# A change to a kernel

A Trainium2 kernel in Tile. Each change is traced through the code before it is run; then its result is given, and at the end why.

## The inputs

From the reference program:

~~~python
kernel_name = 'mk_seq_preln_d1_jaxref_r8_56d71a'
_drawn_inputs = setup_inputs
def setup_inputs(seed: int=0):
    np.random.seed(seed)
    _w = jnp.asarray
    def _L0_attn_setup():
        import math
        import jax, jax.numpy as jnp
        import numpy as np
        B, T, H = (2, 256, 128)
        NH, WINDOW = (16, 32)
        HD = H // NH
        key = jax.random.key(seed)
        ks = jax.random.split(key, 4)
        x = jax.random.normal(ks[0], (B, T, H), dtype=jnp.float32)
        W_qkv = jax.random.normal(ks[1], (H, 3 * H), dtype=jnp.float32) * (1.0 / math.sqrt(H))
        b_qkv = jnp.zeros((3 * H,), dtype=jnp.float32)
        W_out = jax.random.normal(ks[2], (H, H), dtype=jnp.float32) * (1.0 / math.sqrt(H))
        b_out = jnp.zeros((H,), dtype=jnp.float32)
        return {'x': x, 'W_qkv': W_qkv, 'b_qkv': b_qkv, 'W_out': W_out, 'b_out': b_out}
    _L0_attn_in = _L0_attn_setup()
    def _L0_ffn_setup():
        import jax, jax.numpy as jnp
        import numpy as np
        DIM = 128
        HID = 512
        E = 8
        TOPK = 2
        ALPHA = 2.0
        B, T = (1, 256)
        DOWN_SCALE = 0.01
        key = jax.random.key(seed)
        ks = jax.random.split(key, 8)
        s = 1.0 / np.sqrt(DIM)
        sh = 1.0 / np.sqrt(HID)
        return {'x': jax.random.normal(ks[0], (B, T, DIM), jnp.float32), 'w_router': jax.random.uniform(ks[1], (DIM, E), jnp.float32, -s, s), 'w_up': jax.random.uniform(ks[2], (E - 1, DIM, HID), jnp.float32, -s, s), 'w_gate': jax.random.uniform(ks[3], (E - 1, DIM, HID), jnp.float32, -s, s), 'w_down': jax.random.normal(ks[4], (E - 1, HID, DIM), jnp.float32) * DOWN_SCALE, 'ws_up': jax.random.uniform(ks[5], (DIM, HID), jnp.float32, -s, s), 'ws_gate': jax.random.uniform(ks[6], (DIM, HID), jnp.float32, -s, s), 'ws_down': jax.random.normal(ks[7], (HID, DIM), jnp.float32) * DOWN_SCALE}
    _L0_ffn_in = _L0_ffn_setup()
    _d = {'L0_attn_x': _L0_attn_in['x'], 'L0_attn_W_qkv': _L0_attn_in['W_qkv'], 'L0_attn_b_qkv': _L0_attn_in['b_qkv'], 'L0_attn_W_out': _L0_attn_in['W_out'], 'L0_attn_b_out': _L0_attn_in['b_out'], 'L0_ffn_w_router': _L0_ffn_in['w_router'], 'L0_ffn_w_up': _L0_ffn_in['w_up'], 'L0_ffn_w_gate': _L0_ffn_in['w_gate'], 'L0_ffn_w_down': _L0_ffn_in['w_down'], 'L0_ffn_ws_up': _L0_ffn_in['ws_up'], 'L0_ffn_ws_gate': _L0_ffn_in['ws_gate'], 'L0_ffn_ws_down': _L0_ffn_in['ws_down']}
    _x0 = _d['L0_attn_x']
    _d['L0_attn_x'] = jax.random.normal(jax.random.fold_in(jax.random.key(seed), 1), (8, 512, 128), dtype=_x0.dtype)
    del _x0
    return _d
def setup_inputs(seed=0):
    import zlib
    import numpy as np
    out = dict(_drawn_inputs(seed))
    spreads = {'L0_attn_b_qkv': (0.0, 0.1), 'L0_attn_b_out': (0.0, 0.1)}
    factors = {'L0_ffn_w_router': 3.015,
     'L0_ffn_w_up': 2.869,
     'L0_ffn_w_gate': 2.977,
     'L0_ffn_w_down': 2.875}
    for name, (base, spread) in spreads.items():
        noise = np.random.default_rng([zlib.crc32(name.encode()), seed]).standard_normal(out[name].shape)
        drawn = base * np.exp(spread * noise) if base else spread * noise
        out[name] = jnp.asarray(drawn.astype(out[name].dtype))
    for name, factor in factors.items():
        out[name] = (out[name] * factor).astype(out[name].dtype)
    return out
~~~

## The kernel

This version passes the check below.

~~~python
import math
from contextlib import ExitStack
import concourse.bass as bass
import concourse.tile as tile
from concourse import mybir
from concourse.bass import ds
from concourse.masks import make_identity
from concourse._compat import with_exitstack
F32 = mybir.dt.float32
F32R = mybir.dt.float32r
BF16 = mybir.dt.bfloat16
I32 = mybir.dt.int32
AF = mybir.ActivationFunctionType
ALU = mybir.AluOpType
AX = mybir.AxisListType
PSUM = bass.MemoryType.PSUM
DRAM = bass.MemoryType.DRAM
P = 128
NEG = -1.0e30
WARM = (10, 4, 6)
FILL = (1, 1, 0, 1, 1, 1, 1, 0, 2, 0, 1, 1, 0)
def attention(ctx, tc, ps, x, wpk_d, x2a, rows, x2nT, lg, ident, late_setup, filler, man):
    nc = tc.nc
    B, T, D = x.shape
    TH = 256
    HB = T // TH
    NT2 = TH // P
    NQ = TH // 32
    NH = B * HB
    NU = NH * 4
    KC = TH + 32
    SC = 1.0 / math.sqrt(8.0)
    with ExitStack() as c:
        w1 = c.enter_context(tc.tile_pool(name="a_w1", bufs=1))
        w2 = c.enter_context(tc.tile_pool(name="a_w2", bufs=2))
        w3 = c.enter_context(tc.tile_pool(name="a_w3", bufs=3))
        dp = c.enter_context(tc.tile_pool(name="a_dp", bufs=3, space=DRAM))
        dp1 = c.enter_context(tc.tile_pool(name="a_dp1", bufs=1, space=DRAM))
        st = {}
        nhalf = w1.tile([P, NT2], F32, name="nhalf")
        wpk = w1.tile([P, wpk_d.shape[1]], F32, name="wpk")
        wqkv, wout, bo, wr, bqk = (
            wpk[:, 0:384], wpk[:, 384:512], wpk[:, 512:640], wpk[:, 640:648], wpk[:, 648:651]
        )
        wqr = w1.tile([P, 2, 2 * P], F32R, name="wqr")
        qb_t = [w1.tile([P, 2, 4, 4, TH], BF16, name=f"qbd{i}") for i in range(2)]
        kb_t = [w1.tile([P, 2, 4, KC], BF16, name=f"kb{i}") for i in range(2)]
        vs_t = [w1.tile([P, NT2, 288], F32, name=f"vs{i}") for i in range(2)]
        v2_t = [w1.tile([P, NQ * 144 + 56], F32, name=f"v2{i}") for i in range(2)]
        vd_t = [dp1.tile([T + 32, 288], F32, name=f"vd{i}") for i in range(3)]
        mk = w1.tile([P, 160], BF16, name="mk")
        hm = w1.tile([P, 3, 4], F32, name="hm")
        im = w1.tile([P, P], BF16, name="im")
        q0 = [
            a.rearrange("p (h q n) -> p h q n", h=4, q=32)
            for a in (x2nT[:, 0:1024], rows.rearrange("p k c -> p (k c)")[:, 0:1024])
        ]
        k0 = x2nT[:, 1024 : 1024 + 4 * (T + 32)].rearrange("p (g t) -> p g t", g=4)
        def xslice(H):
            return x2a[:, NT2 * H : NT2 * H + NT2, :]
        def load_x(H):
            b, hf = divmod(H, HB)
            nc.sync.dma_start(xslice(H), x[b, TH * hf : TH * hf + TH].rearrange("(t p) d -> p t d", p=P))
        def ln_stats(src, H, tag, fast=False):
            st_ = w2.tile([P, NT2, 6], F32, tag=f"st{tag}", name=f"st{tag}_{H}")
            mv = w2.tile([P, NT2, 2], F32, tag=f"mv{tag}", name=f"mv{tag}_{H}")
            ve = w2.tile([P, NT2], F32, tag=f"ve{tag}", name=f"ve{tag}_{H}")
            rs = w2.tile([P, NT2], F32, tag=f"rs{tag}", name=f"rs{tag}_{H}")
            for t in range(NT2):
                nc.vector.bn_stats(st_[:, t, :], src[:, t])
            for t in range(NT2):
                nc.vector.bn_aggr(mv[:, t, :], st_[:, t, :])
            (nc.vector if fast else nc.gpsimd).tensor_scalar(ve, mv[:, :, 1], 1e-5, None, op0=ALU.add)
            nc.gpsimd.tensor_tensor(rs, ve, nhalf, op=ALU.pow)
            st["ln", tag, H] = mv, rs
        def ln_norm(src, dst, H, tag):
            mv, rs = st.pop(("ln", tag, H))
            for t in range(NT2):
                if t % 2 == 0 or H < 3:
                    nc.vector.tensor_scalar(
                        dst[:, t], src[:, t], mv[:, t, 0:1], rs[:, t : t + 1], op0=ALU.subtract, op1=ALU.mult
                    )
                    continue
                nm = w2.tile([P, 1], F32, tag=f"nm{tag}", name=f"nm{tag}_{H}")
                nc.vector.scalar_tensor_tensor(nm, mv[:, t, 0:1], -1.0, rs[:, t : t + 1], op0=ALU.mult, op1=ALU.mult)
                nc.scalar.activation(dst[:, t], src[:, t], AF.Identity, bias=nm, scale=rs[:, t : t + 1])
        def prep_n(H):
            xn = w2.tile([P, NT2, D], F32, tag="xn", name=f"xn{H}")
            ln_norm(xslice(H), xn, H, "a")
            st["xn", H] = xn
        def prep_b(H):
            xn = st.pop(("xn", H))
            pt = ps.tile([P, 512], F32, tag="m", bufs=2, name=f"pxT{H}")
            for t in range(NT2):
                nc.tensor.transpose(pt[:, P * t : P * t + P], xn[:, t], ident)
            xT = w2.tile([P, TH], F32, tag="xT", name=f"xT{H}")
            nc.scalar.copy(xT, pt[:, :TH])
            st["xT", H] = xT
            if H < 2:
                return
            if H > 2:
                xr = w2.tile([P, 2, TH], F32R, tag="xr", name=f"xr{H}")
                nc.scalar.copy(xr[:, 0], xT)
                nc.gpsimd.tensor_sub(xr[:, 1], xT, xr[:, 0].bitcast(F32))
                st["xr", H] = xr
            st["qk", H] = w2.tile([P, 2, 4, TH], BF16, tag="qk", name=f"qk{H}")
            st["d", H, 0] = dp.tile([2, P, 3, TH], BF16, tag="qd", name=f"qd{H}")
            if H % HB == 0:
                st["kd", H // HB] = dp.tile([2, P, 3, T], BF16, tag="kd", name=f"kd{H}")
            st["d", H, 1] = st["kd", H // HB][:, :, :, TH * (H % HB) : TH * (H % HB) + TH]
        def prep_c(H, w):
            pq = ps.tile([P, 512], F32, tag="m", bufs=2, name=f"pq{H}_{w}")[:, :TH]
            if H > 2:
                for k, (a, d) in enumerate(((0, 0), (1, 0), (0, 1))):
                    nc.tensor.matmul(
                        pq, wqr[:, a, P * w : P * w + P], st["xr", H][:, d], start=k == 0, stop=k == 2
                    )
            else:
                nc.tensor.matmul(pq, wqkv[:, P * w : P * w + P], st["xT", H], start=True, stop=True)
            p3 = st["qk", H][:, w]
            hi = p3[:, 2 * w]
            rm = w2.tile([P, TH], F32, tag="rm", name=f"rm{H}_{w}")
            ro = rm
            if w == 0:
                hi, ro, pq = (
                    hi.rearrange("p (q n) -> p n q", q=32),
                    rm.rearrange("p (q n) -> p n q", q=32),
                    pq.rearrange("p (n q) -> p n q", q=32),
                )
            nc.scalar.activation(hi, pq, AF.Identity, bias=bqk[:, w : w + 1])
            st["c", H, w] = (ro, pq, hi, rm)
        def prep_s(H, *ws, fast=False):
            r = []
            for w in ws:
                ro, pq, hi, rm = st.pop(("c", H, w))
                nc.vector.scalar_tensor_tensor(ro, pq, bqk[:, w : w + 1], hi, op0=ALU.add, op1=ALU.subtract)
                p3 = st["qk", H][:, w]
                h, h2, m, l = (p3[:, k] for k in ((0, 1, 2, 3), (2, 3, 1, 0))[w])
                (nc.scalar.copy if fast else nc.gpsimd.tensor_copy)(m, rm)
                r.append((rm, h, h2, m, l))
            for rm, h, h2, m, l in r:
                nc.vector.tensor_copy(h2, h)
            for rm, h, h2, m, l in r:
                (nc.vector if fast else nc.gpsimd).tensor_sub(l, rm, m)
        def write_qk(H, w):
            for k in (1, 0):
                o = k if w else 1 - k
                nc.sync.dma_start(st["d", H, w][k], st["qk", H][:, w, o : o + 3])
        def prep_d(H, copy=nc.scalar.copy):
            xT = st.pop(("xT", H))
            pv = ps.tile([P, 512], F32, tag="m", bufs=2, name=f"pv{H}")
            for t in range(NT2):
                nc.tensor.matmul(
                    pv[:, P * t : P * t + P], xT[:, P * t : P * t + P], wqkv[:, 2 * P : 3 * P],
                    start=True, stop=True,
                )
            for g2 in range(2):
                copy(
                    vs_t[H % 2].rearrange("p t (a gp b h e) -> p a b t gp h e", a=2, gp=2, b=2, e=9)[:, g2, g2][
                        :, :, :, :, 0:8
                    ],
                    pv[:, : P * NT2].rearrange("p (t gp b h e) -> p b t gp h e", t=NT2, gp=2, b=2, e=8)[:, g2],
                )
        def write_v(H):
            b, hf = divmod(H, HB)
            nc.sync.dma_start(
                vd_t[b % 3][32 + TH * hf : 32 + TH * hf + TH, :].rearrange("(t p) e -> p t e", p=P), vs_t[H % 2]
            )
        def load_k(H):
            b, hf = divmod(H, HB)
            src = st["kd", b].rearrange("c (g r) s t -> (r s) (c g) t", g=4)
            o = 0 if hf else 32
            nc.sync.dma_start(
                kb_t[H % 2][0:96].rearrange("p c g t -> p (c g) t")[:, :, o:KC],
                src[:, :, TH * hf + o - 32 : TH * hf + TH],
            )
        def load_q(H):
            qb = qb_t[H % 2]
            for h4 in range(4):
                nc.sync.dma_start(
                    qb[24 * h4 : 24 * h4 + 24].rearrange("p c g h t -> p (c g) h t")[:, :, h4, :],
                    st["d", H, 0].rearrange("c (g h d) s t -> h (d s) (c g) t", g=4, h=4)[h4],
                )
        def load_v(H):
            b, hf = divmod(H, HB)
            vd = vd_t[b % 3]
            for g2 in range(2):
                src = bass.AP(
                    tensor=vd.tensor,
                    offset=vd.offset + TH * hf * 288 + g2 * 144,
                    ap=[[288, 64], [32 * 288, NQ], [1, 144]],
                )
                nc.sync.dma_start(
                    v2_t[H % 2][64 * g2 : 64 * g2 + 64, : 144 * NQ].rearrange("p (n e) -> p n e", e=144), src
                )
        def scores(i):
            H, n = divmod(i, 4)
            qb, kb = qb_t[H % 2], kb_t[H % 2]
            psc = ps.tile([P, 2, 4, 64], F32, tag="s", bufs=2, name=f"ps{i}")
            st["ps", i] = psc
            if H < 2:
                for tq in (2 * n, 2 * n + 1):
                    o = psc[:, tq % 2]
                    k = TH * H + 32 * tq
                    nc.tensor.matmul(
                        o, im, mk[:, 0 if k else 96 :][:, 0:64].unsqueeze(1).broadcast_to([P, 4, 64]),
                        start=True, stop=False,
                    )
                    nc.tensor.matmul(
                        o, q0[H].rearrange("p h q n -> p n (h q)")[:, tq], k0[:, :, k : k + 64],
                        start=False, stop=True,
                    )
                return
            for j in range(2):
                tq = 2 * n + j
                for g in range(4):
                    for cc in range(2):
                        r = P if cc == j else 96
                        nc.tensor.matmul(
                            psc[:, j, g, :],
                            qb[0:r, cc, g].rearrange("p h (q n) -> p n (h q)", q=32)[:, tq],
                            kb[0:r, cc, g, 32 * tq : 32 * tq + 64],
                            start=cc == 0, stop=cc == 1,
                        )
        def softmax_a(i):
            pss = st.pop(("ps", i)).rearrange("p j g c -> p (j g) c")
            mx = w3.tile([P, 8], F32, tag="mx", name=f"mx{i}")
            nc.vector.tensor_reduce(mx, pss, axis=AX.X, op=ALU.max)
            st["mx", i] = pss, mx
        def softmax_s(i):
            pss, mx = st.pop(("mx", i))
            sm = w3.tile([P, 8, 64], F32, tag="sm", bufs=4, name=f"sm{i}")
            nc.vector.tensor_tensor(sm, pss, mx.unsqueeze(2).broadcast_to([P, 8, 64]), op=ALU.subtract)
            st["sm", i] = sm
        def softmax_b(i):
            pe = st.pop(("sm", i)).rearrange("p s c -> p (s c)")
            nc.scalar.activation(pe, pe, AF.Exp, scale=SC)
            st["pe", i] = pe
        def transp(i):
            pe = st.pop(("pe", i))
            ptp = ps.tile([P, 512], F32, tag="t", bufs=2, name=f"pt{i}")
            for k in range(4):
                nc.tensor.transpose(ptp[:, P * k : P * k + P], pe[:, P * k : P * k + P], ident)
            st["ptp", i] = ptp
        def transp_b(i):
            pT = w3.tile([P, 512], F32, tag="pT", name=f"pT{i}")
            nc.scalar.copy(pT, st.pop(("ptp", i)))
            st["pT", i] = pT
        def attv(i):
            H, n = divmod(i, 4)
            pT = st.pop(("pT", i))
            v2 = v2_t[H % 2]
            pa = ps.tile([P, 2, 2, P], F32, tag="v", bufs=1, name=f"pa{i}")
            for j in range(2):
                for gp in range(2):
                    k = 2 * j + gp
                    nc.tensor.matmul(
                        pa[:, j, gp],
                        pT[:, P * k : P * k + P],
                        v2[:, 144 * (2 * n + j) + 72 * gp : 144 * (2 * n + j) + 72 * gp + P],
                        start=True, stop=True,
                    )
            st["pa", i] = pa
        def attv_b(i):
            pa = st.pop(("pa", i))
            if i % 2 == 0:
                st["av", i // 2] = w3.tile([P, 2, 8, 9], F32, tag="av", name=f"av{i}")
            av = st["av", i // 2]
            for h4 in range(4):
                nc.scalar.copy(
                    av[32 * h4 : 32 * h4 + 32, i % 2].rearrange("p (a b) e -> p a b e", b=2),
                    pa[32 * h4 : 32 * h4 + 32, :, :, :72].rearrange("p j a (b h e) -> p (j a) b h e", b=2, e=9)[
                        :, :, :, h4
                    ],
                )
        def post_a(k):
            avs = st["av", k].rearrange("p u s e -> p (u s) e")
            rc = w3.tile([P, 16], F32, tag="rc", name=f"rc{k}")
            nc.vector.reciprocal(rc, avs[:, :, 8])
            ob = w3.tile([P, 128], F32, tag="ob", name=f"ob{k}")
            nc.gpsimd.tensor_tensor(
                ob.rearrange("p (s e) -> p s e", e=8), avs[:, :, 0:8],
                rc.unsqueeze(2).broadcast_to([P, 16, 8]), op=ALU.mult,
            )
            st["ob", k] = ob
        def post_b(k):
            oT = w3.tile([P, 128], F32, tag="oT", name=f"oT{k}")
            nc.vector.transpose(oT, st.pop(("ob", k)))
            st["oT", k] = oT
        def post_c(k):
            po = ps.tile([P, 512], F32, tag="o", bufs=1, name=f"po{k}")
            nc.tensor.matmul(po[:, :D], st.pop(("oT", k)), wout, start=True, stop=True)
            st["po", k] = po
        def post_d(k):
            nc.vector.tensor_add(x2a[:, k], x2a[:, k], st.pop(("po", k))[:, :D])
        def add_bo(H):
            nc.gpsimd.tensor_add(xslice(H), xslice(H), bo.unsqueeze(1).broadcast_to([P, NT2, D]))
        def rsl(H):
            return rows[:, NT2 * H : NT2 * H + NT2, 0:D]
        def router(H):
            pt = ps.tile([P, 512], F32, tag="o", bufs=1, name=f"pyT{H}")
            for t in range(NT2):
                nc.tensor.transpose(pt[:, P * t : P * t + P], rsl(H)[:, t], ident)
            nc.scalar.copy(x2nT[:, TH * H : TH * H + TH], pt[:, :TH])
        def router_b(H):
            pl = ps.tile([P, 512], F32, tag="o", bufs=1, name=f"pl{H}")
            for t in range(NT2):
                k = NT2 * H + t
                nc.tensor.matmul(pl[:, 8 * t : 8 * t + 8], x2nT[:, P * k : P * k + P], wr, start=True, stop=True)
            nc.scalar.copy(
                lg[:, NT2 * H : NT2 * H + NT2, :], pl[:, : 8 * NT2].rearrange("p (t e) -> p t e", e=8)
            )
        def setup_k(i):
            for cc in range(2):
                m = kb_t[i][96:128, cc]
                nc.vector.tensor_copy(
                    m[:, :, :TH].rearrange("p g (n q) -> p g n q", q=64),
                    mk[96:128, 32 * cc : 32 * cc + 64].unsqueeze(1).unsqueeze(1).broadcast_to([32, 4, TH // 64, 64]),
                )
                nc.vector.tensor_copy(
                    m[:, :, TH:KC], mk[96:128, 32 * cc : 32 * cc + 32].unsqueeze(1).broadcast_to([32, 4, 32])
                )
        def zero_q(i, cc):
            nc.gpsimd.memset(qb_t[i][0:96, cc].bitcast(F32), 0.0)
        def ones_v(i):
            for g2 in range(2):
                nc.gpsimd.memset(
                    vs_t[i].rearrange("p t (a gp b h e) -> p a b t gp h e", a=2, gp=2, b=2, e=9)[:, g2, g2][
                        :, :, :, :, 8:9
                    ],
                    1.0,
                )
        def direct_mm(H, w):
            p = ps.tile([P, 512], F32, tag="ttvo"[2 * H + w], bufs=2 - H, name=f"pq{H}_{w}")[:, :TH]
            nc.tensor.matmul(p, wqkv[:, P * w : P * w + P], st["xT", H], start=True, stop=True)
            st["p", H, w] = p
        def direct_q(H, o, n):
            pq = st["p", H, 0][:, o : o + n].rearrange("p (n q) -> p q n", q=32)
            for h in range(4):
                nc.scalar.activation(
                    q0[H][:, h, :, o // 32 : (o + n) // 32], pq, AF.Identity,
                    bias=hm[:, 1, h : h + 1], scale=hm[:, 0, h : h + 1],
                )
        def direct_k(H, o, n):
            k = 32 + TH * H + o
            nc.vector.scalar_tensor_tensor(
                k0[:, :, k : k + n], st["p", H, 1][:, o : o + n].unsqueeze(1).broadcast_to([P, 4, n]), bqk[:, 1:2],
                hm[:, 2].unsqueeze(2).broadcast_to([P, 4, n]), op0=ALU.add, op1=ALU.mult,
            )
        man1 = ExitStack()
        man1.enter_context(tc.manual_schedule())
        load_x(0)
        load_x(1)
        nc.sync.dma_start(wpk, wpk_d)
        nc.vector.memset(nhalf, -0.5)
        mkf = w1.tile([P, 64], F32, name="mkf")
        nc.vector.memset(mkf[96:128], 0.0)
        nc.vector.memset(vs_t[0], 0.0)
        nc.vector.memset(k0[:, :, 0:32], 0.0)
        def warm(n):
            st["warm"] = st.get("warm", 0) + 1
            pw = ps.tile([P, 512], F32, tag="o", bufs=1, name=f"warm{st['warm']}")
            for k in range(n):
                nc.tensor.matmul(
                    pw, nc.const_aps.tensor(1.0, [P, P], BF16), nc.const_aps.tensor(1.0, [P, 512], BF16),
                    start=True, stop=True,
                )
        warm(WARM[0])
        make_identity(nc, ident)
        prv, own = mkf[96:128, 0:32], mkf[96:128, 32:64]
        nc.gpsimd.affine_select(prv, prv, pattern=[[1, 32]], base=0, channel_multiplier=-1, compare_op=ALU.is_gt, fill=NEG)
        nc.gpsimd.affine_select(own, own, pattern=[[-1, 32]], base=0, channel_multiplier=1, compare_op=ALU.is_ge, fill=NEG)
        nc.scalar.copy(
            qb_t[0][96:128, 0, 0].rearrange("p h (q n) -> p h q n", q=32),
            ident[96:128, 96:128].unsqueeze(1).unsqueeze(3).broadcast_to([32, 4, 32, NQ]),
        )
        nc.scalar.copy(
            qb_t[0][0:96, 1].rearrange("p g h t -> p (g h t)").bitcast(F32), nc.const_aps.tensor(0.0, [96, 8 * TH], F32)
        )
        zero_q(0, 0)
        zr = k0[0:32, 0, 0:32].unsqueeze(1).broadcast_to([32, 9, 32])
        qi = qb_t[0][96:128, 0, 0].rearrange("p h t -> p (h t)").unsqueeze(1)
        nc.sync.dma_start(vd_t[0][0:32, :].rearrange("p (a b) -> p a b", b=32), zr)
        load_x(2)
        load_x(3)
        nc.sync.dma_start(
            qb_t[0][96:128].rearrange("p c g h t -> p (c g) (h t)")[:, 1:8], qi.broadcast_to([32, 7, 4 * TH])
        )
        nc.sync.dma_start(
            qb_t[1][96:128].rearrange("p c g h t -> p (c g) (h t)"), qi.broadcast_to([32, 8, 4 * TH])
        )
        for i in (1, 2):
            nc.sync.dma_start(vd_t[i][0:32, :].rearrange("p (a b) -> p a b", b=32), zr)
        nc.vector.tensor_reduce(
            hm[:, 0], ident.rearrange("p (g h d) -> p h g d", g=4, h=4), axis=AX.XY, op=ALU.add
        )
        nc.vector.memset(mk, 0.0)
        nc.vector.tensor_reduce(
            hm[:, 2], ident.rearrange("p (g h) -> p g h", g=4), axis=AX.X, op=ALU.add
        )
        nc.vector.tensor_copy(im.rearrange("p (h q) -> p h q", h=4), ident[:, 96:128].unsqueeze(1).broadcast_to([P, 4, 32]))
        nc.vector.tensor_copy(mk[96:128, 0:64], mkf[96:128])
        nc.vector.tensor_copy(mk[96:128, 64:96], prv)
        nc.vector.memset(mk[96:128, 96:128], NEG)
        nc.vector.tensor_copy(mk[96:128, 128:160], own)
        for v in v2_t:
            nc.vector.memset(v[:, NQ * 144 :], 0.0)
        nc.vector.memset(kb_t[0][0:96].rearrange("p c g t -> p (c g) t")[:, :, 0:32], 0.0)
        ln_stats(xslice(0), 0, "a", True)
        ln_stats(xslice(1), 1, "a", True)
        prep_n(0)
        prep_b(0)
        nc.vector.tensor_scalar(hm[:, 1], hm[:, 0], bqk[:, 0:1], None, op0=ALU.mult)
        prep_n(1)
        prep_b(1)
        ones_v(0)
        nc.gpsimd.memset(vs_t[1], 0.0)
        ones_v(1)
        setup_k(1)
        nc.sync.dma_start(kb_t[0][96:128], kb_t[1][96:128])
        ln_stats(xslice(2), 2, "a", True)
        direct_mm(0, 0)
        direct_mm(0, 1)
        direct_q(0, 0, P)
        direct_k(0, 0, P)
        prep_d(0, nc.vector.tensor_copy)
        write_v(0)
        direct_k(0, P, P)
        direct_q(0, P, P)
        load_v(0)
        bvb = w1.tile([P, P], F32, name="bvb")
        nc.gpsimd.tensor_copy(bvb, bqk[:, 2:3].broadcast_to([P, P]))
        def late_pro(i):
            if i == 0:
                direct_mm(1, 0)
                direct_mm(1, 1)
                prep_n(2)
                prep_d(1)
                write_v(1)
                zero_q(1, 0)
                zero_q(1, 1)
                direct_q(1, 0, TH)
            if i == 1:
                direct_k(1, 0, TH)
                pb = ps.tile([P, 512], F32, tag="o", bufs=1, name="pb")
                nc.tensor.matmul(pb[:, :D], bvb, wout, start=True, stop=True)
                nc.vector.tensor_add(bo, bo, pb[:, :D])
            if i == 2:
                nc.scalar.copy(wqr[:, 0], wqkv[:, 0 : 2 * P])
                nc.gpsimd.tensor_sub(wqr[:, 1], wqkv[:, 0 : 2 * P], wqr[:, 0].bitcast(F32))
                nc.vector.memset(kb_t[0][96:128, 0, :, 0:32], NEG)
        def ok(H):
            return 0 <= H < NH
        def even(i, d):
            return i >= d and (i - d) % 2 == 0 and (i - d) // 2 < 2 * NH
        for i in range(NU + len(FILL)):
            H, n = divmod(i, 4)
            if i == NU:
                man1.close()
                man.enter_context(tc.manual_schedule(engines={mybir.EngineType.PE}))
            if 0 <= i - 4 < NU:
                attv_b(i - 4)
            if 0 <= i - 1 < NU:
                softmax_b(i - 1)
            if i < NU:
                scores(i)
            if 0 <= i - 2 < NU:
                transp(i - 2)
                transp_b(i - 2)
            if even(i, 8):
                post_d((i - 8) // 2)
            tt = [(G, i - 4 * (G - 2) - (G == 2)) for G in range(max(2, H), min(NH, H + 5))]
            for G, o in tt:
                if o in (2, 3):
                    prep_s(G, 3 - o)
                if o == -8 and G > 3:
                    load_x(G)
                if o == -3:
                    ln_stats(xslice(G), G, "a")
            if n == 0 and ok(H - 3):
                ln_stats(xslice(H - 3), H - 3, "b")
            for G, o in tt:
                if o == 0:
                    prep_b(G)
                if o in (1, 2):
                    prep_c(G, 2 - o)
                if o == 3:
                    prep_d(G)
            if n == 2 and ok(H - 3):
                router(H - 3)
            if n == 0 and ok(H - 4):
                router_b(H - 4)
            for G, o in tt:
                if o == -1 and G > 2:
                    prep_n(G)
            if n == 1 and ok(H - 3):
                ln_norm(xslice(H - 3), rsl(H - 3), H - 3, "b")
            for G, o in tt:
                if o == 3:
                    write_qk(G, 1)
                if o == 4:
                    write_qk(G, 0)
                    write_v(G)
                    load_k(G)
                if o == 5:
                    load_q(G)
            if n == 3 and ok(H + 1):
                load_v(H + 1)
            if n == 1 + (i < 4) and ok(H):
                add_bo(H)
            if i < NU:
                softmax_a(i)
            late_pro(i)
            if even(i, 6):
                post_a((i - 6) // 2)
            if even(i, 7):
                post_b((i - 7) // 2)
            if i < NU:
                softmax_s(i)
            if 0 <= i - 3 < NU:
                attv(i - 3)
            if even(i, 7):
                post_c((i - 7) // 2)
            if i >= NU:
                filler(FILL[i - NU])
            if i >= 13 and i % 4 == 1:
                late_setup((i - 13) // 4)
SL = 256
HL = 128
SPL = range(3, 7)
RF = (4, 3)
LEFT = 1
EARLY = (8,)
def ffn(ctx, tc, ps, sh, x2a, rows, x2nT, lg, ident, xs_d, w_ug, w_down, out, NT, NH):
    nc = tc.nc
    D = 128
    NB = NT // P
    U32 = mybir.dt.uint32
    NE = w_ug.shape[0]
    NF = max((NT + (HL - 1) * (NE - j) - j) // SL for j in range(NE + 1))
    NS = NF + NE
    split, filler, sg_t, man, shs = sh
    with ExitStack() as c:
        w1 = c.enter_context(tc.tile_pool(name="b_w1", bufs=1))
        w2 = c.enter_context(tc.tile_pool(name="b_w2", bufs=2))
        w3 = c.enter_context(tc.tile_pool(name="b_w3", bufs=3))
        w6 = c.enter_context(tc.tile_pool(name="b_w6", bufs=6))
        S3 = [P, NB, 8]
        k8 = w1.tile([P, 8], F32, name="k8")
        nc.gpsimd.iota(k8, pattern=[[-1, 8]], base=8, channel_multiplier=0, allow_small_or_imprecise_dtypes=True)
        sid = w1.tile([P, NS], F32, name="sid")
        for o, n in ((0, NF), (NF, NE)):
            nc.gpsimd.iota(
                sid[:, o : o + n], pattern=[[1, n]], base=0, channel_multiplier=0, allow_small_or_imprecise_dtypes=True
            )
        pid = w1.tile([P, 1], F32, name="pid")
        nc.gpsimd.iota(pid, pattern=[[0, 1]], base=0, channel_multiplier=1, allow_small_or_imprecise_dtypes=True)
        uo = w1.tile([P, 2, P], BF16, name="uo")
        uof = w1.tile([P, P], F32, name="uof")
        nc.vector.memset(uof, 1.0)
        nc.vector.tensor_copy(uo[:, 1], uof)
        nc.gpsimd.affine_select(uof, uof, pattern=[[1, P]], base=0, channel_multiplier=-1, compare_op=ALU.is_gt, fill=0.0)
        nc.vector.tensor_copy(uo[:, 0], uof)
        smk = w1.tile([P, 8, NB], F32, name="smk")
        nc.vector.memset(smk, 1.0)
        nc.vector.memset(smk[:, :, 0:1], 0.0)
        def t3(n):
            return w1.tile(S3, F32, name=n)
        mx = w1.tile([P, NB], F32, name="r_mx")
        nc.vector.tensor_reduce(mx, lg, axis=AX.X, op=ALU.max)
        oh = t3("r_oh")
        nc.vector.tensor_tensor(oh, lg, mx.unsqueeze(2).broadcast_to(S3), op=ALU.is_ge)
        nc.vector.tensor_tensor(oh, oh, k8.unsqueeze(1).broadcast_to(S3), op=ALU.mult)
        km = w1.tile([P, NB], F32, name="r_km")
        nc.vector.tensor_reduce(km, oh, axis=AX.X, op=ALU.max)
        nc.vector.tensor_tensor(oh, oh, km.unsqueeze(2).broadcast_to(S3), op=ALU.is_equal)
        ohb = w1.tile(S3, BF16, name="r_ohb")
        nc.vector.tensor_copy(ohb, oh)
        filler(RF[0])
        ex = t3("r_ex")
        nc.gpsimd.tensor_tensor(ex, lg, mx.unsqueeze(2).broadcast_to(S3), op=ALU.subtract)
        with tc.issue_after(shs["silu"].ins):
            nc.scalar.activation(ex.rearrange("p b e -> p (b e)"), ex.rearrange("p b e -> p (b e)"), AF.Exp)
        filler(RF[1])
        pr = ps.tile([P, 2, NB * 8], F32, tag="o", bufs=1, name="pr")
        for i in range(2):
            nc.tensor.matmul(
                pr[:, i], uo[:, i], ohb.rearrange("p b e -> p (b e)"), start=True, stop=True
            )
        tot = w1.tile([P, 8, NB], F32, name="r_tot")
        nc.vector.tensor_copy(tot, pr[:, 1].rearrange("p (b e) -> p e b", e=8))
        prt = w1.tile([P, 8, NB], F32, name="r_prt")
        nc.vector.tensor_tensor(prt, pr[:, 0].rearrange("p (b e) -> p e b", e=8), tot, op=ALU.subtract)
        inc = w1.tile([P, 8, NB], F32, name="r_inc")
        nc.vector.tensor_tensor_scan(
            inc.rearrange("p e b -> p (e b)"), smk.rearrange("p e b -> p (e b)"), tot.rearrange("p e b -> p (e b)"),
            0.0, op0=ALU.mult, op1=ALU.add,
        )
        one8 = w1.tile([P, 8], F32, name="r_one8")
        nc.vector.memset(one8, 1.0)
        def blocks(n, sc, of):
            i = w1.tile([P, 8], I32, name=f"r_{n}i")
            nc.vector.tensor_scalar(i, inc[:, :, NB - 1], sc, of, op0=ALU.mult, op1=ALU.add)
            f = w1.tile([P, 8], F32, name=f"r_{n}f")
            nc.vector.tensor_copy(f, i)
            return f
        def sums(n, f):
            u = w1.tile([P, 8], F32, name=f"r_{n}u")
            nc.vector.tensor_tensor_scan(u, one8, f, 0.0, op0=ALU.mult, op1=ALU.add)
            return u
        nc.vector.tensor_add(prt, prt, inc)
        hf = blocks("h", 1.0 / HL, 0.5 - 0.5 / HL)
        hu = sums("h", hf)
        base = w1.tile([P, 8], F32, name="r_base")
        nc.vector.tensor_sub(base, hu, hf)
        nc.vector.memset(base[:, 7:8], float(NH))
        ps3 = t3("r_ps3")
        nc.vector.scalar_tensor_tensor(
            ps3.rearrange("p b e -> p e b"), base.unsqueeze(2).broadcast_to([P, 8, NB]), float(HL), prt,
            op0=ALU.mult, op1=ALU.add,
        )
        nc.vector.tensor_mul(ps3, ps3, oh)
        posf = w1.tile([P, NB], F32, name="r_posf")
        nc.vector.tensor_reduce(posf, ps3, axis=AX.X, op=ALU.add)
        pos = w1.tile([P, NB], U32, name="r_pos")
        nc.vector.tensor_copy(pos, posf)
        sm = w1.tile([P, NB], F32, name="r_sm")
        nc.vector.tensor_reduce(sm, ex, axis=AX.X, op=ALU.add)
        nc.vector.reciprocal(sm, sm)
        nc.vector.tensor_scalar(rows[:, :, D + 1], sm, 2.0, None, op0=ALU.mult)
        pf = blocks("p", 1.0 / SL, -0.5 / SL)
        of = w1.tile([P, 8], F32, name="r_of")
        nc.vector.scalar_tensor_tensor(of, pf, -2.0, hf, op0=ALU.mult, op1=ALU.add)
        pu, ou = sums("p", pf), sums("o", of)
        npu = w1.tile([P, 2], I32, name="r_npu")
        nc.vector.tensor_copy(npu[:, 0:1], pu[:, 6:7])
        nc.vector.tensor_copy(npu[:, 1:2], ou[:, 6:7])
        nc.vector.tensor_scalar(of, of, float(HL), None, op0=ALU.mult)
        nc.vector.tensor_scalar(pf, pf, float(SL), None, op0=ALU.mult)
        cmp = w1.tile([P, NS, 7], F32, name="r_cmp")
        sta = w1.tile([P, NS], F32, name="r_sta")
        nc.vector.tensor_scalar(sta[:, 0:NF], sid[:, 0:NF], float(SL), None, op0=ALU.mult)
        nc.vector.tensor_scalar(sta[:, NF:], sid[:, NF:], float(HL), pf[:, 0:1], op0=ALU.mult, op1=ALU.add)
        for o, n, t in ((0, NF, pu), (NF, NE, ou)):
            nc.vector.tensor_tensor(
                cmp[:, o : o + n], sid[:, o : o + n].unsqueeze(2).broadcast_to([P, n, 7]),
                t[:, 0:7].unsqueeze(1).broadcast_to([P, n, 7]), op=ALU.is_ge,
            )
        eidf = w1.tile([P, NS], F32, name="r_eidf")
        nc.vector.tensor_reduce(eidf, cmp[:, :, 0:6], axis=AX.X, op=ALU.add)
        eid = w1.tile([P, NS], I32, name="r_eid")
        nc.vector.tensor_copy(eid, eidf)
        wix = w1.tile([P, NS], U32, name="r_wix")
        nc.vector.tensor_scalar(eidf, eidf, float(P), pid, op0=ALU.mult, op1=ALU.add)
        nc.vector.tensor_copy(wix, eidf)
        for o, n, w in ((0, NF, of[:, 0:7]), (NF, NE, pf[:, 1:8])):
            nc.vector.tensor_mul(cmp[:, o : o + n], cmp[:, o : o + n], w.unsqueeze(1).broadcast_to([P, n, 7]))
        stf = w1.tile([P, NS], F32, name="r_stf")
        nc.vector.tensor_reduce(stf, cmp, axis=AX.X, op=ALU.add)
        nc.vector.tensor_add(stf, stf, sta)
        sti = w1.tile([P, NS], I32, name="r_sti")
        nc.vector.tensor_scalar(sti, stf, float((NH - 2) * HL), None, op0=ALU.min)
        wd = w1.tile([P, NE, 4, D], F32, name="wd")
        for e in range(NE):
            nc.sync.dma_start(wd[:, e], w_down[e].rearrange("(c p) d -> p c d", p=P))
        wrow = w_ug.rearrange("e p i n -> (e p) (i n)")
        scat = []
        st = {}
        NT2 = SL // P
        def rows_of(s):
            return SL if s < NF else HL
        def sl_load(s):
            xs = w6.tile([P, NT2, 132], F32, tag="xs", name=f"xs{s}")
            r = nc.sync.value_load(sti[0:1, s : s + 1], min_val=0, max_val=(NH - 2) * HL)
            n = rows_of(s)
            nc.sync.dma_start(xs[:, 0 : n // P], xs_d[ds(r, n), :].rearrange("(t p) c -> p t c", p=P))
            st["xs", s] = xs
        def sl_gather(s):
            wf = w3.tile([P, 2 * 512], F32, tag="wf", name=f"wf{s}")
            nc.gpsimd.indirect_dma_start(
                wf, None, wrow, bass.IndirectOffsetOnAxis(ap=wix[:, s : s + 1], axis=0),
                bounds_check=NE * P - 1, oob_is_err=False,
            )
            st["wf", s] = wf
        def sl_split(s):
            if rows_of(s) == HL:
                return
            wf = st.pop(("wf", s))
            wh = w2.tile([P, 2, 2 * 512], F32R, tag="wh", name=f"wh{s}")
            nc.scalar.copy(wh[:, 0], wf)
            nc.vector.tensor_sub(wh[:, 1], wf, wh[:, 0].bitcast(F32))
            st["wh", s] = wh
        def sl_x(s):
            xs = st["xs", s]
            pt = ps.tile([P, SL], F32, tag="o", bufs=1, name=f"sx{s}")
            n = rows_of(s)
            for t in range(n // P):
                nc.tensor.transpose(pt[:, P * t : P * t + P], xs[:, t, 0:D], ident)
            if n == HL:
                xf = w3.tile([P, HL], F32, tag="xsf", name=f"xsf{s}")
                nc.scalar.copy(xf, pt[:, 0:HL])
                st["xh", s] = xf
                return
            xh = w3.tile([P, 2, SL], F32R, tag="xsh", name=f"xsh{s}")
            nc.scalar.copy(xh[:, 0], pt)
            nc.vector.tensor_sub(xh[:, 1], pt, xh[:, 0].bitcast(F32))
            st["xh", s] = xh
        def sl_up(s, q):
            n = rows_of(s)
            xh = st["xh", s]
            w = st["wf", s] if n == HL else st["wh", s]
            if q == 0:
                st["hT", s] = w3.tile([P, 4, SL], F32, tag="ehT", name=f"ehT{s}")
            pu = []
            for i in (1, 0):
                p = ps.tile([P, 2, SL], F32, tag="ms"[q], bufs=2, name=f"eu{s}_{q}_{i}")
                for c in range(2):
                    o = 512 * i + P * (2 * q + c)
                    if n == HL:
                        nc.tensor.matmul(p[:, c, 0:HL], w[:, o : o + P], xh, start=True, stop=True)
                        continue
                    for k, (a, d) in enumerate(((0, 0), (0, 1), (1, 0))):
                        nc.tensor.matmul(p[:, c], w[:, a, o : o + P], xh[:, d], start=k == 0, stop=k == 2)
                pu.append(p[:, :, 0:n])
            sg = sg_t(f"e{s}_{q}").rearrange("p (c n) -> p c n", c=2)[:, :, 0:n]
            nc.scalar.activation(sg, pu[0], AF.Silu)
            nc.vector.tensor_mul(st["hT", s][:, 2 * q : 2 * q + 2, 0:n], pu[1], sg)
        def sl_down(s):
            xs, hT = st.pop(("xs", s)), st.pop(("hT", s))
            ev = nc.tensor.value_load(eid[0:1, s : s + 1], min_val=0, max_val=NE - 1)
            yo = w3.tile([P, NT2, D], F32, tag="yo", name=f"yo{s}")
            for t in range(rows_of(s) // P):
                k = t if rows_of(s) == SL else s % 2
                py = ps.tile([P, D], F32, tag="vt"[k], bufs=k + 1, name=f"ey{s}_{t}")
                for k in range(4):
                    nc.tensor.matmul(
                        py, hT[:, k, P * t : P * t + P], wd[:, ds(ev, 1), k, :].rearrange("p o n -> p (o n)"),
                        start=k == 0, stop=k == 3,
                    )
                nc.vector.tensor_scalar(yo[:, t], py, xs[:, t, D + 1 : D + 2], None, op0=ALU.mult)
                o = nc.gpsimd.indirect_dma_start(
                    out, bass.IndirectOffsetOnAxis(ap=xs[:, t, D : D + 1].bitcast(U32), axis=0), yo[:, t], None,
                    bounds_check=NT - 1, oob_is_err=False, compute_op=ALU.add,
                )
                for j in scat:
                    tc.declare_no_dep(o.ins, j.ins, reason="distinct rows")
                scat.append(o)
        sc = []
        for k in range(NB):
            i = nc.gpsimd.indirect_dma_start(
                xs_d, bass.IndirectOffsetOnAxis(ap=pos[:, k : k + 1], axis=0), rows[:, k, :], None,
                bounds_check=NH * HL - 1, oob_is_err=False,
            )
            for j in sc:
                tc.declare_no_dep(i.ins, j.ins, reason="distinct rows")
            sc.append(i)
            if k in EARLY:
                sl_gather(EARLY.index(k))
        def slots(q):
            LA = 3
            for s in q[:LA]:
                if ("wf", s) not in st:
                    with tc.issue_after(sc[-1].ins) if q[0] == 0 else ExitStack():
                        sl_gather(s)
                sl_load(s)
            if q[0] == 0:
                filler(64 + len(SPL) - LEFT - shs["done"])
                rg = man
            else:
                rg = ExitStack()
                rg.enter_context(tc.manual_schedule(engines={mybir.EngineType.PE}))
            with ExitStack() as late:
                if q[0] == 0:
                    for k in ("silu", "mul"):
                        late.enter_context(tc.issue_after(shs[k].ins))
                sl_split(q[0])
            with rg:
                sl_x(q[0])
                filler(LEFT if q[0] == 0 else 0)
                for i in range(len(q) + 1):
                    for s in q[i + LA : i + LA + 1]:
                        sl_load(s)
                        sl_gather(s)
                    nxt = q[i + 1 : i + 2]
                    for s in nxt:
                        with ExitStack() as late:
                            if s == 1:
                                for k in ("silu", "mul"):
                                    late.enter_context(tc.issue_after(shs[k].ins))
                            sl_split(s)
                    for s in q[i : i + 1]:
                        sl_up(s, 0)
                    for s in nxt:
                        sl_x(s)
                    for s in q[i : i + 1]:
                        sl_up(s, 1)
                    if i > 0:
                        sl_down(q[i - 1])
        F0, O0 = NT // SL - 2, NE // 2
        slots([*range(F0), *range(NF, NF + O0)])
        full, odd = (nc.values_load(npu[0:1, i : i + 1], min_val=0, max_val=m) for i, m in ((0, NF), (1, NE)))
        for cnt, lo, hi, o in ((full, F0, F0 + 1, 0), (full, F0 + 1, NF, 0), (odd, O0, NE, NF)):
            with tc.If(cnt > lo):
                slots([*range(o + lo, o + hi)])
@with_exitstack
def tile_block(
    ctx: ExitStack,
    tc: tile.TileContext,
    x, wpk, w_ug, w_down, ws_ug, ws_down,
    out,
):
    nc = tc.nc
    B, T, D = x.shape
    NT = B * T
    NH = (NT + w_ug.shape[0] * (HL - 1)) // HL + 2
    cp = ctx.enter_context(tc.tile_pool(name="cp", bufs=1))
    dr = ctx.enter_context(tc.tile_pool(name="dr", bufs=1, space=DRAM))
    ident = cp.tile([P, P], F32, name="ident")
    x2a = cp.tile([P, NT // P, D], F32, name="x2a")
    rows = cp.tile([P, NT // P, 132], F32, name="rows")
    x2nT = cp.tile([P, NT], F32, name="x2nT")
    lg = cp.tile([P, NT // P, 8], F32, name="lg")
    z = cp.tile([P, 132], F32, name="z")
    xs_d = dr.tile([NH * HL, 132], F32, name="xs_d")
    ps = ctx.enter_context(tc.tile_pool(name="ps", bufs=1, space=PSUM))
    shp = ctx.enter_context(tc.tile_pool(name="shp", bufs=1))
    wsh = shp.tile([P, 2, 2, 512], F32R, name="wsh")
    wsf = shp.tile([P, 4, D], F32, name="wsf")
    wsd = shp.tile([P, 2, 4, D], F32R, name="wsd")
    def sg_t(n):
        return shp.tile([P, 512], F32, tag="sg", bufs=3, name=f"sg{n}")
    def xh_t(b):
        return shp.tile([P, 2, 512], F32R, tag="xh", bufs=2, name=f"xh{b}")
    def split(src, hi, lo, k):
        (nc.scalar.copy if k % 2 == 0 else nc.gpsimd.tensor_copy)(hi, src)
        nc.vector.tensor_sub(lo, src, hi.bitcast(F32))
    shs = {"done": 0}
    outf = out.rearrange("b t d -> (b t) d")
    def sh_split(b):
        xh = xh_t(b)
        split(x2nT[:, 512 * b : 512 * b + 512], xh[:, 0], xh[:, 1], 0)
        return xh, []
    def sh_hidden(b, hc, xh, hT):
        pu = []
        for i in (1, 0):
            p = ps.tile([P, 512], F32, tag="ms"[hc % 2], bufs=2, name=f"su{b}_{hc}_{i}")
            for k, (a, d) in enumerate(((0, 0), (0, 1), (1, 0))):
                nc.tensor.matmul(
                    p, wsh[:, i, a, P * hc : P * hc + P], xh[:, d], start=k == 0, stop=k == 2
                )
            pu.append(p)
        sg = sg_t(f"{b}_{hc}")
        shs["silu"] = nc.scalar.activation(sg, pu[0], AF.Silu)
        hf = shp.tile([P, 512], F32, tag="hf", bufs=5, name=f"hf{b}_{hc}")
        shs["mul"] = nc.vector.tensor_mul(hf, pu[1], sg)
        if b not in SPL:
            hT.append(hf)
            return
        h = shp.tile([P, 2, 512], F32R, tag="hT", bufs=5, name=f"hT{b}_{hc}")
        nc.scalar.copy(h[:, 0], hf)
        shs["mul"] = nc.vector.tensor_sub(h[:, 1], hf, h[:, 0].bitcast(F32))
        hT.append(h)
    def sh_down(b, hT, q):
        if q == 0:
            shs["py"] = ps.tile([P, 512], F32, tag="v", bufs=1, name=f"sy{b}")
        py = shs["py"]
        for k in range(4 if b not in SPL else 3):
            if b not in SPL:
                nc.tensor.matmul(
                    py[:, P * q : P * q + P], hT[k][:, P * q : P * q + P], wsf[:, k],
                    start=k == 0, stop=k == 3,
                )
            else:
                nc.tensor.matmul(
                    py, wsd[:, k // 2, q], hT[q][:, k % 2], start=q == 0 and k == 0, stop=q == 3 and k == 2
                )
        if q == 3 and b in SPL:
            shs["yT"] = sg_t(f"y{b}")
            nc.scalar.copy(shs["yT"], py)
    def sh_out(b):
        py = shs["py"]
        if b in SPL:
            py = ps.tile([P, 512], F32, tag="t", bufs=2, name=f"sz{b}")
            for t in range(4):
                nc.tensor.transpose(py[:, P * t : P * t + P], shs["yT"][:, P * t : P * t + P], ident)
        nc.vector.tensor_add(
            x2a[:, 4 * b : 4 * b + 4], x2a[:, 4 * b : 4 * b + 4], py.rearrange("p (t d) -> p t d", t=4)
        )
        nc.sync.dma_start(
            outf[512 * b : 512 * b + 512].rearrange("(t p) d -> p t d", p=P), x2a[:, 4 * b : 4 * b + 4]
        )
    def chunks():
        prev = None
        nbk = NT // 512
        for b in range(nbk + 1):
            cur = (b,) + sh_split(b) if b < nbk else None
            sp = prev and prev[0] in SPL
            for hc in range(4):
                if cur:
                    sh_hidden(b, hc, *cur[1:])
                    yield
                if prev and hc == 0:
                    for k in range(4):
                        sh_down(prev[0], prev[2], k)
                        if sp or k < 3:
                            yield
                    if not sp:
                        sh_out(prev[0])
                        yield
                if sp and hc == 1:
                    sh_out(prev[0])
                    yield
            prev = cur
    gen = chunks()
    def filler(n):
        for _ in range(n):
            next(gen, None)
            shs["done"] += 1
    NXC = 8
    def late_setup(k):
        if k == 0:
            nc.vector.memset(z, 0.0)
            nc.gpsimd.iota(z[:, D : D + 1].bitcast(I32), pattern=[[0, 1]], base=1 << 20, channel_multiplier=0)
            nc.gpsimd.iota(rows[:, :, D : D + 1].bitcast(I32), pattern=[[P, NT // P], [0, 1]], base=0, channel_multiplier=1)
            nc.vector.memset(rows[:, :, D + 2 :], 0.0)
            for i in range(2):
                shs[i] = sg_t(f"w{i}")
                nc.sync.dma_start(shs[i], ws_ug[:, i])
            nc.sync.dma_start(wsf, ws_down.rearrange("(c p) d -> p c d", p=P))
        elif k <= NXC:
            nb = NH * HL // P
            o, e = nb * (k - 1) // NXC, nb * k // NXC
            nc.sync.dma_start(
                xs_d[P * o : P * e].rearrange("(s p) c -> p s c", p=P), z.unsqueeze(1).broadcast_to([P, e - o, 132])
            )
            if k < 7:
                w = (k - 1) // 2
                hi, lo = (wsh[:, w, i] if w < 2 else wsd[:, i] for i in range(2))
                src = shs[w] if w < 2 else wsf
                if k % 2:
                    nc.scalar.copy(hi, src)
                else:
                    nc.vector.tensor_sub(lo, src, hi.bitcast(F32))
    man = ExitStack()
    attention(ctx, tc, ps, x, wpk, x2a, rows, x2nT, lg, ident, late_setup, filler, man)
    ffn(
        ctx, tc, ps, (split, filler, sg_t, man, shs), x2a, rows, x2nT, lg, ident, xs_d,
        w_ug, w_down, out.rearrange("b t d -> (b t) d"), NT, NH,
    )
def layout(i):
    import numpy as np
    def perm(w):
        return w.reshape((4, 4, 8) + w.shape[1:]).swapaxes(0, 1).reshape(w.shape)
    i = {k.split("_", 2)[2]: np.asarray(v) for k, v in i.items()}
    bq, bk, bv = i["b_qkv"].reshape(3, 128)
    wpk = np.concatenate(
        [
            i["W_qkv"], perm(i["W_out"]), np.broadcast_to(i["b_out"], (128, 128)), i["w_router"],
            np.stack([bq, bk, perm(bv)], axis=1),
        ],
        axis=1,
    )
    return {
        "x": i["x"], "wpk": wpk, "w_ug": np.stack([i["w_up"], i["w_gate"]], axis=2), "w_down": i["w_down"],
        "ws_ug": np.stack([i["ws_up"], i["ws_gate"]], axis=1), "ws_down": i["ws_down"],
    }
_OUTS = [((8, 512, 128), "float32")]
def kernel(**inputs):
    import numpy as _np
    import concourse.bacc as _bacc
    import concourse.tile as _tile
    from concourse import mybir as _mybir
    from concourse.bass_utils import run_bass_kernel_spmd as _run
    nc = _bacc.Bacc("TRN2", target_bir_lowering=False, num_devices=1)
    arrays, args = {}, []
    for name, a in layout(inputs).items():
        a = _np.ascontiguousarray(a)
        arrays[f"in_{name}_dram"] = a
        args.append(nc.dram_tensor(f"in_{name}_dram", a.shape, _mybir.dt.from_np(a.dtype), kind="ExternalInput").ap())
    for i, (shape, dtype) in enumerate(_OUTS):
        dt = _mybir.dt.from_np(_np.dtype(dtype))
        args.append(nc.dram_tensor(f"out_{i}_dram", shape, dt, kind="ExternalOutput").ap())
    with _tile.TileContext(nc, schedule_with_timeline_sim=True) as tc:
        tile_block(tc, *args)
    r = _run(nc, [arrays], core_ids=[0])
    got = tuple(r.results[0][f"out_{i}_dram"] for i in range(len(_OUTS)))
    return got[0]
~~~

## The check

Each version is built for the chip and then run in the instruction-level simulator with its race detector on. The run must end, and the outputs must be finite and agree with the reference within bounds. A version can fail by a data race, a semaphore race, a deadlock, NaN or inf, wrong values, a read of memory that it has not written, or a refusal by the build. The simulator fills memory that was never written with NaN and refuses most reads of bytes that still belong to an earlier tile. Tile gives a tile its slot at its first write; tiles of one tag take their slots in the order in which the code first writes them, while other ready work may be reordered; a deadlock over slots is found when the kernel is built.

## Change 1, to the kernel above

~~~diff
--- before.py
+++ after.py
@@ -334,9 +334,9 @@
             p = ps.tile([P, 512], F32, tag="ttvo"[2 * H + w], bufs=2 - H, name=f"pq{H}_{w}")[:, :TH]
             nc.tensor.matmul(p, wqkv[:, P * w : P * w + P], st["xT", H], start=True, stop=True)
             st["p", H, w] = p
-        def direct_q(H, o, n):
+        def direct_q(H, o, n, hs=range(4)):
             pq = st["p", H, 0][:, o : o + n].rearrange("p (n q) -> p q n", q=32)
-            for h in range(4):
+            for h in hs:
                 nc.scalar.activation(
                     q0[H][:, h, :, o // 32 : (o + n) // 32], pq, AF.Identity,
                     bias=hm[:, 1, h : h + 1], scale=hm[:, 0, h : h + 1],
@@ -432,20 +432,23 @@
         nc.gpsimd.tensor_copy(bvb, bqk[:, 2:3].broadcast_to([P, P]))
         def late_pro(i):
             if i == 0:
+                prep_n(2)
+            if i == 1:
                 direct_mm(1, 0)
                 direct_mm(1, 1)
-                prep_n(2)
                 prep_d(1)
                 write_v(1)
                 zero_q(1, 0)
                 zero_q(1, 1)
-                direct_q(1, 0, TH)
-            if i == 1:
-                direct_k(1, 0, TH)
+                direct_q(1, 0, TH, (0, 1))
+            if i == 2:
+                direct_q(1, 0, TH, (2, 3))
+                direct_k(1, 0, P)
+            if i == 3:
+                direct_k(1, P, P)
                 pb = ps.tile([P, 512], F32, tag="o", bufs=1, name="pb")
                 nc.tensor.matmul(pb[:, :D], bvb, wout, start=True, stop=True)
                 nc.vector.tensor_add(bo, bo, pb[:, :D])
-            if i == 2:
                 nc.scalar.copy(wqr[:, 0], wqkv[:, 0 : 2 * P])
                 nc.gpsimd.tensor_sub(wqr[:, 1], wqkv[:, 0 : 2 * P], wqr[:, 0].bitcast(F32))
                 nc.vector.memset(kb_t[0][96:128, 0, :, 0:32], NEG)
@@ -475,7 +478,7 @@
                     prep_s(G, 3 - o)
                 if o == -8 and G > 3:
                     load_x(G)
-                if o == -3:
+                if o == -3 + (G == 3):
                     ln_stats(xslice(G), G, "a")
             if n == 0 and ok(H - 3):
                 ln_stats(xslice(H - 3), H - 3, "b")
@@ -506,17 +509,19 @@
                     load_q(G)
             if n == 3 and ok(H + 1):
                 load_v(H + 1)
-            if n == 1 + (i < 4) and ok(H):
+            if n == 1 and i > 1 and ok(H):
                 add_bo(H)
+            if i == 6:
+                add_bo(0)
             if i < NU:
                 softmax_a(i)
-            late_pro(i)
             if even(i, 6):
                 post_a((i - 6) // 2)
             if even(i, 7):
                 post_b((i - 7) // 2)
             if i < NU:
                 softmax_s(i)
+            late_pro(i)
             if 0 <= i - 3 < NU:
                 attv(i - 3)
             if even(i, 7):
~~~

### Trace

1. The hunks in order.
 - `direct_q` gains `hs=range(4)`, choosing which head copies of `q0[H]` it writes.
 - `late_pro` is spread over i = 0..3. It touches PSUM tags "v", "o" and "m", and `q0[1]`, `k0`, `vs_t[1]`, `vd_t[0]`, `qb_t[1]`, `bo`, `wqr` and `kb_t[0]`.
 - `ln_stats` for G == 3 fires at o == -2 instead of -3.
 - `add_bo` fires at n == 1 with i > 1, plus `add_bo(0)` at i == 6.
 - `late_pro(i)` moves from after `softmax_a` to after `softmax_s`, still ahead of `attv(i - 3)`.
 No tile, shape or tag is new.

2. Does the split `direct_q` still write all of `q0[1]`? `late_pro(1)` passes `(0, 1)` and `late_pro(2)` passes `(2, 3)`, each with o = 0 and n = 256, so the last index of `q0[H]` runs 0..8. All four heads are written by i = 2. The first read is `scores(4)`, where H = 1, through `q0[H]`. The default still serves both `direct_q(0, ...)` calls. `q0[1]` aliases `rows` columns 0..1023, and the next writer there is `late_setup(0)` at i = 13, while the last reader is `scores(7)`. The halves are complete in time.

3. `k0` coverage. `direct_k(1, 0, P)` at i = 2 has k = 32 + 256 = 288 and writes 288..416. `direct_k(1, P, P)` at i = 3 writes 416..544. `scores(3)` reads at most 224 + 64 = 288, which comes from `direct_k(0, ...)`. `scores(4)` starts at 256 and reaches 352; `scores(7)` ends at 256 + 224 + 64 = 544. Both new writes come before `scores(4)` in the code, so Tile records a read after write.

4. Slots of "v" (one buffer). `"ttvo"[2]` gives `pq1_0` tag "v", now written at i = 1. Its last reader is `direct_q(1, 0, TH, (2, 3))` on ScalarE at i = 2. The next "v" tile is `pa0` in `attv(0)`, called at i = 3. The release is traced an iteration earlier, and the ScalarE read waits only for the matmul at i = 1, `hm`, and older ScalarE work. Nothing there waits on `pa0`, so no loop forms.

5. Slots of "o" (one buffer). `pq1_1` takes "o" at i = 1, after the `warm1` tile, which has no reader. Its readers are `direct_k` at i = 2 and i = 3. `pb` is written next, and inside `late_pro(3)` the line `direct_k(1, P, P)` precedes `nc.tensor.matmul(pb[:, :D], ...)`. Could the PE queue hold something that this VectorE read needs? Before the `pb` matmul, PE holds `scores(3)`, `transp(1)` and `prep_c(2, 0)`. VectorE, before the second `direct_k`, needs `scores(3)` for its softmax and `prep_c(2, 1)` from i = 2 for `prep_s(2, 1)`; all of these precede `pb` on PE. Other users of "o" start with `post_c(0)` at i = 7. The wait chain runs backwards only.

6. Slots of "m" (two buffers). The order changes: `pxT2` at i = 1 (`prep_b(2)`, since o = i - 1 = 0) now precedes `pv1` from `prep_d(1)`. Then `pq2_1` at i = 2 reuses the slot of `pxT2`, released by the `xT2` copy. `pq2_0` at i = 3 reuses the slot of `pv1`, released by the two ScalarE copies at i = 1. At i = 4, `pv2` needs `pq2_1`, whose last reader is `prep_s(2, 1)` at i = 3. `pxT3` needs `pq2_0`, whose last reader `prep_s(2, 0)` stands earlier in that same iteration. Each release is traced before its reuse.

7. The "xT" tag has two buffers and is the tightest new lifetime. `xT2` is written at i = 1 before `late_pro(1)` reads `xT1`. `xT2` takes the slot of `xT0`, finished by `prep_d(0)` in the prologue; `xT1` still holds its own slot for `direct_mm(1, ...)` and `prep_d(1)`. `xT3` comes at i = 4, after `prep_d(1)` has popped and released `xT1`. Had three been live together the build would stall; only two are.

8. `prep_b(2)` at i = 1 pops `st["xn", 2]`. `prep_n(2)` stays in `late_pro(0)`, using the statistics from the prologue's `ln_stats(xslice(2), 2, "a", True)`. The key exists.

9. `ln_stats(3)`: for G = 3, o = i - 4 = -2 at i = 2, with G in `range(2, 5)`. `ln_norm(3)` comes at o == -1, i = 3, so its key exists. With two buffers, `mva3` reuses the slot of `mva1`, consumed by `prep_n(1)`. For G = 4 the condition remains o == -3 at i = 5. Each G gets exactly one call.

10. Is V of half 1 ready? `write_v(1)` is traced at i = 1 and `load_v(1)` at i = 3 (n == 3), reading `vd_t[0]`. The Trainium skill states that two DMAs on one queue do not order a read behind a write and that a completion wait is needed; both accesses are Tile-tracked on `vd_t[0]`, so Tile emits that semaphore wait. The consumer is `attv(4)` at i = 7. `vs_t[1]` is next rewritten by `prep_d(3)` at i = 7, after `write_v(1)`.

11. The bias. `bo` is updated at i = 3. `add_bo` fires at i = 5 (H = 1), 6 (H = 0), 9 (H = 2), up to 29 (H = 7), with NH = 8 * 2 = 16 continuing to i = 61 (H = 15). At i = 1 it is blocked by `i > 1`; no half is doubled or missed. `post_d(0)` adds into `x2a[:, 0]` at i = 8, after i = 6, so even the rounding order is kept. `ln_stats(xslice(0), 0, "b")` reads at i = 12. No addition meets the old `bo`.

12. Remaining moves. `wqr` is written at i = 3 and first read by `prep_c(3, 1)` at i = 5 (H > 2). The `kb_t[0][96:128, 0, :, 0:32]` memset at i = 3 follows the prologue DMA into those partitions and precedes `scores(8)`. `zero_q(1, ...)` at i = 1 precedes `load_q(3)` at i = 9. GpSimd touches only SBUF in these lines. ScalarE reads of `pq1_0` and VectorE reads of `pq1_1` are in different banks, "v" and "o".

13. Weighing: no fault was found. The change is reordering within program-ordered queues, with every producer and every slot release traced ahead of its user. The riskiest access is the longer-held `pq1_1` in the single "o" slot, closed by `direct_k(1, P, P)` standing before the `pb` matmul. The forecast is that the version will pass.

Verdict before the run: it passes the check (chance of passing: 95 in 100).

### Result

The version passed the check.

## Why change 1 passed

A near version deadlocked:

~~~text
DeadlockException: Deadlock detected!
Tile pb_318 (needed by I-319, InstMatmult from kernel.py::448) is waiting for a slot of tag 'o' of pool 'ps' (bufs=1); all of that tag's slots are held by pq1_1_272.
If the tiles on a line above must be live at the same time, raise bufs= for their tag or give some of them another tag.
  line 986, in kernel: with _tile.TileContext(nc, schedule_with_timeline_sim=True) as tc:
~~~

From that version to this one:

~~~diff
--- before.py
+++ after.py
@@ -445,9 +445,9 @@
                 direct_q(1, 0, TH, (2, 3))
                 direct_k(1, 0, P)
+            if i == 3:
+                direct_k(1, P, P)
                 pb = ps.tile([P, 512], F32, tag="o", bufs=1, name="pb")
                 nc.tensor.matmul(pb[:, :D], bvb, wout, start=True, stop=True)
                 nc.vector.tensor_add(bo, bo, pb[:, :D])
-            if i == 3:
-                direct_k(1, P, P)
                 nc.scalar.copy(wqr[:, 0], wqkv[:, 0 : 2 * P])
                 nc.gpsimd.tensor_sub(wqr[:, 1], wqkv[:, 0 : 2 * P], wqr[:, 0].bitcast(F32))
@@ -510,6 +510,8 @@
             if n == 3 and ok(H + 1):
                 load_v(H + 1)
-            if n == 1 + 2 * (i < 4) and ok(H):
+            if n == 1 and i > 1 and ok(H):
                 add_bo(H)
+            if i == 6:
+                add_bo(0)
             if i < NU:
                 softmax_a(i)
~~~

The place most open to failure is tag "o", which has one buffer. The change splits the read of `pq1_1` into `direct_k(1, 0, P)` at i = 2 and `direct_k(1, P, P)` at i = 3, so the tile stays live an iteration longer. `pb` needs the same slot. In this version `direct_k(1, P, P)` stands immediately before the `pb` allocation and its matmul, so the last reader of `pq1_1` comes first and needs nothing from `pb`.

The near version made `pb` at i = 2 and ran `direct_k(1, P, P)` at i = 3. Its message says that `pb_318`, needed by an `InstMatmult`, waits for tag 'o', whose slots are all "held by pq1_1_272". The holder's remaining reader stood behind `nc.vector.tensor_add(bo, bo, pb[:, :D])` on VectorE, under `manual_schedule`, and that add needs `pb`. This closes the cycle; the message names the tiles, and the VectorE leg is the likely reading.

In the kernel before the change, one `direct_k(1, 0, TH)` ahead of `pb` did all the reading. The deciding rule, from the message and the code: where `manual_schedule` fixes the order on the reader's engine, a one-buffer tag's next tile must not be needed ahead of the previous tile's last reader.

On a chip. No chip run of this version is shown, and a pass in the simulator leaves that open.

The trace in hindsight. The forecast was right, and step 5 decided it: it asked whether anything ahead of the second `direct_k` needs `pb`, and step 13 names that line as the one that closes the risk. The near version's run confirms that the reverse order deadlocks.

Step 2 is false in "the next writer there is `late_setup(0)` at i = 13". At i = 13, H = 3 and n = 1, so `ln_norm(xslice(H - 3), rsl(H - 3), H - 3, "b")` writes `rows` columns first, earlier in the same iteration. `scores(7)` still precedes it.

The pass settles the slot doubts of steps 4 to 7 as far as the build goes.

To carry over. When a read of a tile in a one-buffer tag is split and part of it postponed, check that the last part still stands before the first write of the next tile of that tag, and that nothing queued ahead of it needs that tile.
